# A change to a kernel

A Trainium2 kernel in Tile. Each change is traced through the code before it is run; then its result is given, and at the end why.

## The inputs

From the reference program:

~~~python
kernel_name = 'mk_cond_resid_d1_seqx_r4_8c6c49'
_drawn_inputs = setup_inputs
def setup_inputs(seed: int=0):
    np.random.seed(seed)
    _w = jnp.asarray
    def _rec_inputs():
        import jax
        import jax.numpy as jnp
        _rk = jax.random.key(seed)
        x = -0.0002928 + 1 * jax.random.normal(jax.random.fold_in(_rk, 1), (64, 64, 256), jnp.float32)
        _lenS = 64 - jax.random.randint(jax.random.fold_in(_rk, 7), (64,), 0, max(1, 64 // 4) + 1, jnp.int32)
        _lenS2 = 64 - jax.random.randint(jax.random.fold_in(_rk, 8), (64,), 0, max(1, 64 // 4) + 1, jnp.int32)
        cond_256 = -0.106481 + 1.03144 * jax.random.normal(jax.random.fold_in(_rk, 11), (64, 64), jnp.float32)
        return (x, cond_256)
    x, cond_256 = _rec_inputs()
    def _L0_cond_setup():
        import jax, jax.numpy as jnp
        import numpy as np
        TOP_K = 2
        EPS = 1e-06
        B, S, H, G, E, M = (2, 512, 256, 64, 8, 512)
        key = jax.random.key(seed)
        ks = jax.random.split(key, 16)
        s_h = 1.0 / np.sqrt(H)
        s_g = 1.0 / np.sqrt(G)
        s_m = 1.0 / np.sqrt(M)
        return {'x': jax.random.normal(ks[0], (B, S, H), jnp.float32), 'genre_embed': jax.random.normal(ks[1], (B, 1, G), jnp.float32), 'rms_w': jnp.ones((H,), jnp.float32), 'wg_W': jax.random.normal(ks[2], (H, E), jnp.float32) * s_h, 'wg_b': jnp.zeros((E,), jnp.float32), 'gg_W': jax.random.normal(ks[3], (G, E), jnp.float32) * s_g, 'gg_b': jnp.zeros((E,), jnp.float32), 'W1': jax.random.normal(ks[4], (E, H, M), jnp.float32) * s_h, 'b1': jnp.zeros((E, M), jnp.float32), 'W2': jax.random.normal(ks[5], (E, M, M), jnp.float32) * s_m, 'b2': jnp.zeros((E, M), jnp.float32), 'W3': jax.random.normal(ks[6], (E, M, H), jnp.float32) * s_m, 'b3': jnp.zeros((E, H), jnp.float32)}
    _L0_cond_all = _L0_cond_setup()
    _L0_cond_in = {k: v for k, v in _L0_cond_all.items() if k in ('rms_w', 'wg_W', 'wg_b', 'gg_W', 'gg_b', 'W1', 'b1', 'W2', 'b2', 'W3', 'b3')}
    del _L0_cond_all
    return {'x': x, 'cond_256': cond_256, 'L0_cond_rms_w': _L0_cond_in['rms_w'], 'L0_cond_wg_W': _L0_cond_in['wg_W'], 'L0_cond_wg_b': _L0_cond_in['wg_b'], 'L0_cond_gg_W': _L0_cond_in['gg_W'], 'L0_cond_gg_b': _L0_cond_in['gg_b'], 'L0_cond_W1': _L0_cond_in['W1'], 'L0_cond_b1': _L0_cond_in['b1'], 'L0_cond_W2': _L0_cond_in['W2'], 'L0_cond_b2': _L0_cond_in['b2'], 'L0_cond_W3': _L0_cond_in['W3'], 'L0_cond_b3': _L0_cond_in['b3']}
def setup_inputs(seed=0):
    import zlib
    import numpy as np
    out = dict(_drawn_inputs(seed))
    spreads = {'L0_cond_rms_w': (1.0, 0.2),
     'L0_cond_wg_b': (0.0, 0.1),
     'L0_cond_gg_b': (0.0, 0.1),
     'L0_cond_b1': (0.0, 0.32),
     'L0_cond_b2': (0.0, 0.1),
     'L0_cond_b3': (0.0, 0.1)}
    factors = {}
    for name, (base, spread) in spreads.items():
        noise = np.random.default_rng([zlib.crc32(name.encode()), seed]).standard_normal(out[name].shape)
        drawn = base * np.exp(spread * noise) if base else spread * noise
        out[name] = jnp.asarray(drawn.astype(out[name].dtype))
    for name, factor in factors.items():
        out[name] = (out[name] * factor).astype(out[name].dtype)
    return out
~~~

## The kernel

This version passes the check below. Parts that the changes do not touch are left out, as marked.

~~~python
from contextlib import ExitStack
import numpy as np
import concourse.bass as bass
import concourse.tile as tile
from concourse import mybir
from concourse.bass import ts
from concourse.masks import make_identity
from concourse._compat import with_exitstack
F32 = mybir.dt.float32
F16 = mybir.dt.float16
I32 = mybir.dt.int32
AF = mybir.ActivationFunctionType
ALU = mybir.AluOpType
AX = mybir.AxisListType
EPS = 1e-6
BIG = 3.0e38
SHAPES = [
    (5, 6, (16, 15, 14, 12, 11, 11, 10, 9)),
    (7, 2, (16, 16, 15, 12, 12, 12, 11, 10)),
    (6, 3, (16, 16, 16, 15, 14, 12, 12, 11)),
    (6, 4, (16, 16, 15, 12, 12, 12, 11, 10)),
    (7, 1, (16, 16, 16, 16, 14, 12, 12, 11)),
# ... lines 23 to 62 left out
):
    nc = tc.nc
    V = nc.vector
    P = 128
    B, S, H = x.shape
    G = cond.shape[1]
    E, _, M = W1.shape
    NT = B * S
    NI = NT // P
    TPB = 4
    NG = NI // TPB
    HC = H // P
    MC = M // P
    REP = P // B
    TOPK = 2
    NA = 8
    GA = NA // TPB
    NB = NI - NA
    BT = 128
    SQ = 32
    NPAIR = NT * TOPK
    NREST = (NPAIR - TOPK * BT + E * (BT - 1)) // BT
    NSURE = (NPAIR - E * BT) // BT
    NQ = (NSURE - 3 * E) // 4
    NP = (NSURE - E - 4 * NQ) // 2
    KN = 3
    NQT = min(q for q, _, _ in SHAPES)
    NS = len(SHAPES)
    RING = 3
    SLOTS = 4
    M2, HB = M // 2, MC // 2
    GC = 16
    NCH = TOPK * NI // GC
    xrows = x.rearrange("b s h -> (b s) h")
    orows = out.rearrange("b s h -> (b s) h")
    xr = xrows.rearrange("(p i) h -> p i h", p=P)
    our = orows.rearrange("(p i) h -> p i h", p=P)
    cwdA = tc.dram_tile([NT, E], F32, name="cwdA")
    cwdR = tc.dram_tile([NT, E], F32, name="cwdR")
    const = ctx.enter_context(tc.tile_pool(name="const", bufs=1))
    wall = ctx.enter_context(tc.tile_pool(name="wall", bufs=1))
    psum = ctx.enter_context(tc.tile_pool(name="psum", bufs=1, space=bass.MemoryType.PSUM))
    PB = [psum.tile([P, 512], F32, tag=f"pb{k}", name=f"pb{k}") for k in range(8)]
    def buf(pool, shape, name, dt=F32):
        return pool.tile(shape, dt, tag=name, name=name)
    rings = {}
    def ring(pool, shape, tag, bufs, b, dt=F32):
        if tag not in rings:
            rings[tag] = [buf(pool, shape, f"{tag}_{k}", dt) for k in range(bufs)]
        return rings[tag][b % bufs]
    rwT = const.tile([P, HC], F32, name="rwT")
    wg_in = const.tile([P, HC, E], F32, name="wg_in")
    cond_sb = const.tile([B, G], F32, name="cond_sb")
    gg_sb = const.tile([G + 2, E], F32, name="gg_sb")
    vecs = const.tile([2 * E * MC, P], F32, name="vecs")
    b3_sb = const.tile([P, E, H], F32, name="b3_sb")
    w1r = [wall.tile([P, HC, M], F32, name=f"w1r{k}") for k in range(RING)]
    w2a = wall.tile([P, E, MC, M], F32, name="w2a")
    w3r = [wall.tile([P, MC, H], F32, name=f"w3r{k}") for k in range(RING)]
    big = wall.tile([P, NG - GA, TPB, H], F32, name="big")
    bigf = big.rearrange("p j k h -> p (j k h)")
    hid = [wall.tile([P, MC, SLOTS * BT], F32, name=f"hid{k}") for k in range(2)]
    ident = const.tile([P, P], F32, name="ident")
    make_identity(nc, ident)
    nc.gpsimd.dma_start(cond_sb, cond)
    nc.gpsimd.dma_start(gg_sb[G : G + 1, :], gg_b.unsqueeze(0))
    nc.gpsimd.dma_start(gg_sb[G + 1 : G + 2, :], wg_b.unsqueeze(0))
    ones = const.tile([P, P], F32, name="ones")
    V.memset(ones, 1.0)
    ones16 = const.tile([P, P], F16, name="ones16")
    V.memset(ones16, 1.0)
    tri = const.tile([P, P], F16, name="tri")
    nc.gpsimd.affine_select(
        out=tri, in_=ones16, pattern=[[1, P]], compare_op=ALU.is_gt, fill=0.0, base=0, channel_multiplier=-1
    )
    ntri = const.tile([P, P], F16, name="ntri")
    V.memset(ntri, -1.0)
    nc.gpsimd.affine_select(
        out=ntri, in_=ntri, pattern=[[1, P]], compare_op=ALU.is_ge, fill=0.0, base=0, channel_multiplier=-1
    )
    fresh = const.tile([P, NB, E], F32, name="fresh")
    V.memset(fresh, 0.0)
    V.memset(fresh[:, :, 0:1], -BIG)
    iotx = const.tile([P, P, GC], F16, name="iotx")
    nc.gpsimd.iota(iotx, [[1, P], [0, GC]], base=0, channel_multiplier=0, allow_small_or_imprecise_dtypes=True)
    iot = const.tile([P, 1], F32, name="iot")
    nc.gpsimd.iota(iot, [[0, 1]], base=0, channel_multiplier=1, allow_small_or_imprecise_dtypes=True)
    KE = KN * E
    eidx = const.tile([P, E], F32, name="eidx")
    nc.gpsimd.iota(eidx, [[1, E]], base=0, channel_multiplier=0, allow_small_or_imprecise_dtypes=True)
    shp = const.tile([P, NS, E + 2], F32, name="shp")
    known = [
# ... lines 155 to 157 left out
    each = np.ascontiguousarray(np.broadcast_to(np.array(known, np.float32), (P, NS, E + 2)))
    nc.gpsimd.dma_start(shp, nc.inline_tensor(each, name="shapes").ap())
    whole = const.tile([P, GC, NREST], F16, name="whole")
    OFFA = NT // 2 - 4
    assert OFFA % NI >= NA
    toka = const.tile([P, NA], F32, name="toka")
    nc.gpsimd.iota(toka, [[1, NA]], base=-OFFA, channel_multiplier=NI, allow_small_or_imprecise_dtypes=True)
    both = const.tile([P, P // 2], F32, name="both")
    nc.gpsimd.tensor_tensor(both, ident[:, 0 : P // 2], ident[:, P // 2 : P], ALU.add)
    quad = const.tile([P, SQ], F32, name="quad")
    nc.gpsimd.tensor_tensor(quad, both[:, 0:SQ], both[:, SQ : 2 * SQ], ALU.add)
    idxA = const.tile([P, E], I32, name="idxA")
    idxR = const.tile([P, NREST], I32, name="idxR")
    ebt = const.tile([P, 1], I32, name="ebt")
    nex = const.tile([P, 1], I32, name="nex")
    vT = const.tile([P, 2, E, MC], F32, name="vT")
    xin = [big[:, j % (NG - GA)] for j in range(NG)]
    def load_x(j, n=1):
        k = j % (NG - GA)
        nc.sync.dma_start(
            big[:, k : k + n], xr[:, j * TPB : (j + n) * TPB, :].rearrange("p (j k) h -> p j k h", j=n)
        )
    gx = ctx.enter_context(tc.tile_pool(name="gx", bufs=1))
    def t2(name, n, dt=F32):
        return buf(gx, [P, n], name, dt)
    def t3(name, n):
        return buf(gx, [P, n, E], name)
    def te(name, dt=F32):
        return buf(gx, [P, E], name, dt)
# ... lines 187 to 196 left out
    TB = [PB[k] for k in (0, 1, 2, 5, 4)]
    def squares(i, eng):
        xi = xin[i // TPB][:, i % TPB, :]
        if eng == "A":
            nc.scalar.activation(sqs[eng], xi, AF.Square, accum_out=ss[:, i : i + 1])
        else:
            V.tensor_tensor_reduce(sqs[eng], xi, xi, 1.0, 0.0, ALU.mult, ALU.add, ss[:, i : i + 1])
    def turn(j, c, n, eng, bank):
        turn_pe(j, c, bank)
        turn_copy(n, eng, bank)
    def turn_pe(j, c, bank, ks=range(TPB)):
        for k in ks:
            nc.tensor.transpose(TB[bank][:, ts(k, P)], xin[j][:, k, ts(c, P)], ident)
    def turned(n):
        return hid[1 - n // 4][:, n % 4] if n < 8 else (qs[0] + mixA[2:])[n - 8]
    def turn_copy(n, eng, bank):
        tp, xTc = TB[bank], turned(n)
        if eng == "V":
            V.tensor_copy(xTc, tp)
        else:
            nc.scalar.copy(xTc, tp)
    def gates(c, bufs):
        for q, n in enumerate(bufs):
            nc.tensor.matmul(
                PB[3][32 * q : 32 * q + 32, :],
                lhsT=wg_sb[:, c, :],
                rhs=turned(n),
                start=c == 0,
                stop=c == HC - 1,
            )
    HT = TPB * P // 2
    def gates_2(bufs, bank, order):
        for q, c in order:
            for h in range(2):
                r = 32 * (2 * q + h)
                nc.tensor.matmul(
                    bank[r : r + 32, 0:HT],
                    lhsT=wg_sb[:, c, :],
                    rhs=turned(bufs[q][c])[:, ts(h, HT)],
                    start=c == 0,
                    stop=c == HC - 1,
                )
    def upright_2(dst):
        gtp = dst[:, 0:HT].rearrange("p (k r) -> p k r", k=2)
        for k in range(2):
            nc.tensor.transpose(gtp[:, k], gTs[:, ts(k, P)], ident)
        return gtp.rearrange("p k (q e) -> p q k e", q=4)[:, :, :, 0:E]
    def upright(bank):
        gtp = bank.rearrange("p (k r) -> p k r", k=TPB)
        for k in range(TPB):
            nc.tensor.transpose(gtp[:, k], gTs[:, ts(k, P)], ident)
        return gtp.rearrange("p k (q e) -> p q k e", q=TPB)[:, :, :, 0:E]
    def token_numbers():
        for h, b in ((0, -NT // 2), (1, 1)):
            nc.gpsimd.iota(
                tokw[ts(h, P // 2)],
                [[1, NI], [0, NREST]],
                base=b,
                channel_multiplier=NI,
                allow_small_or_imprecise_dtypes=True,
            )
    def busy(n):
        one = nc.const_aps.tensor(1.0, [P, P], F32)
        for _ in range(n):
            nc.tensor.matmul(PB[3][:, 0:P], lhsT=one, rhs=one, start=True, stop=True)
        nc.tensor.matmul(PB[3][:, 0 : P // 2], lhsT=one, rhs=one[:, 0 : P // 2], start=True, stop=True)
# ... lines 263 to 281 left out
        def over_e(self, t):
            return t.unsqueeze(2).to_broadcast([P, self.n, E])
        def over_i(self, t):
            return t.unsqueeze(1).to_broadcast([P, self.n, E])
        def along(self, t):
            return t.unsqueeze(2).to_broadcast([P, E, self.n])
# ... lines 288 to 343 left out
        def ranks(self):
            at = self.inc[:, 0 : 1 + E * self.n : self.n]
            nc.tensor.matmul(self.adj, lhsT=tri, rhs=at[:, 1:], start=True, stop=False)
            nc.tensor.matmul(self.adj, lhsT=ntri, rhs=at[:, 0:E], start=False, stop=True)
        def totals(self):
            at = self.inc[:, 0 : 1 + E * self.n : self.n]
            nc.tensor.matmul(self.tot, lhsT=ones16, rhs=at, start=True, stop=True)
        def pick(self, dst):
            V.tensor_tensor(self.pre, self.slot.unsqueeze(1).to_broadcast([P, TOPK, E, self.n]), self.ohe, ALU.mult)
            with nc.allow_low_precision(reason="one term of the sum is not 0, and ranks are exact"):
                V.tensor_reduce(dst, self.pre.rearrange("p k e i -> p k i e"), AX.X, ALU.add)
        def exps(self):
            nc.scalar.activation(self.w, self.w, AF.Exp)
            nc.scalar.activation(self.t["d2"], self.t["d2"], AF.Exp)
        def weights(self):
            den, d2 = self.t["den"], self.t["d2"]
            V.tensor_reduce(den, self.w, AX.X, ALU.add)
            V.reciprocal(den, den)
            V.tensor_tensor(d2, d2, den, ALU.mult)
        def spread(self, cwd, cw8, i0):
            by_token = [self.ohe[:, k].rearrange("p e i -> p i e") for k in range(TOPK)]
            nc.gpsimd.tensor_tensor(self.cw8, by_token[0], self.over_e(self.t["den"]), ALU.mult)
            nc.gpsimd.tensor_tensor(self.w, by_token[1], self.over_e(self.t["d2"]), ALU.mult)
            nc.gpsimd.tensor_tensor(self.cw8, self.cw8, self.w, ALU.add)
            nc.gpsimd.dma_start(cwd.rearrange("(p i) e -> p i e", p=P)[:, i0 : i0 + cw8.shape[1], :], cw8)
# ... lines 369 to 373 left out
    fills, loads, fetches, fetched = [], [], [], []
    def load_weights(e, parts=(0, 1, 2)):
        for k in parts:
            dst, src = (
                (w1r[e % RING], W1[e].rearrange("(p c) m -> p c m", c=HC)),
                (w2a[:, e], W2[e].rearrange("(c p) n -> p c n", p=P)),
                (w3r[e % RING], W3[e].rearrange("(c p) h -> p c h", p=P)),
            )[k]
            loads.append(nc.sync.dma_start(dst, src))
    left = [NA + i for i in (0, 1, 4, 5, 2, 3, 6, 7)] + list(range(NA + 8, NI))
    def some(n):
        for _ in range(n):
            squares(left.pop(0), "V")
    def first_part():
# ... lines 388 to 429 left out
        nc.tensor.transpose(cps, cond_sb, ident[:B, :B])
        pA.norm(True)
        nc.gpsimd.dma_start(cwdA.rearrange("(p i) e -> p i e", p=P)[:, NA:NI, :], cw8B[:, NA:NI, :])
        nc.scalar.copy(gTs[:, 0:HT], PB[3][:, 0:HT])
        nc.scalar.copy(condT[0:G], cps.unsqueeze(2).to_broadcast([G, B, REP]))
        turn_pe(GA, 0, 0)
        raw = upright_2(PB[4])
        nc.tensor.matmul(gps, lhsT=condT.rearrange("g b r -> g (b r)"), rhs=gg_sb, start=True, stop=True)
        chosen = pA.choose(raw, gps)
        next(chosen)
# ... lines 440 to 462 left out
        for _ in range(2):
            squares(left.pop(0), "A")
        V.scalar_tensor_tensor(
            pA.slot, pA.inc[:, 1:].rearrange("p (e i) -> p e i", e=E), -1.0, pA.along(pA.adj), ALU.add, ALU.add
# ... lines 467 to 469 left out
        GH = GC // 4
# ... lines 471 to 478 left out
                turn_pe(j0, 0, 3, [g0 // GH])
        pA.totals()
        turn_pe(j0, 0, 3, [TPB - 1])
        turn_copy(8, "A", 3)
        V.tensor_scalar(sa[:, 0:E], tabA, 0.0, float(NT), ALU.is_equal, ALU.mult)
        V.scalar_tensor_tensor(idxA, tabA, float(OFFA), sa[:, 0:E], ALU.add, ALU.add)
        V.tensor_copy(totA1, pA.tot)
        some(3)
    def other_loads():
        load_weights(1, (0,))
        tc.add_manual_dep(
            loads[2].ins,
            fetches[0].ins.name,
            mybir.DependencyInfo(mybir.DependencyClass.Sync, mybir.DependencyReason.DATA),
            reason="the first tile's rows go first",
        )
        load_weights(0, (2,))
        load_weights(1, (1,))
        load_weights(2, (0,))
        nc.sync.dma_start(b3_sb[:, 0:2], b3[0:2].unsqueeze(0).to_broadcast([P, 2, H]))
        load_weights(1, (2,))
        load_weights(2, (1,))
    def second_part():
        j0 = GA + 4
# ... lines 503 to 520 left out
    def third_part():
        nc.scalar.copy(gTs[:, 0:HT], PB[7][:, 0:HT])
        some(len(left))
    def last_upright():
        nc.scalar.copy(
            graw[:, NA + 4 * TPB : NI, :].rearrange("p (q k) e -> p q k e", q=4), upright_2(PB[6])
        )
    mms = []
    def table(n=TOPK * NI):
        while mms and mms[0][2] < n:
            lo, hi, g = mms.pop(0)
            nc.tensor.matmul(PB[7][:, 0:NREST], lhsT=lo, rhs=hi, start=(g == 0), stop=(g == TOPK * NI - 1))
    def rest():
        V.memset(pB.same[:, :, 0:1], 0.0)
        pB.norm(False)
        yield 2000
        for _ in pB.choose(None, ggate):
# ... lines 538 to 558 left out
        def across(t):
            return t.unsqueeze(1).to_broadcast([P, E, E])
        def down(t):
            return t.unsqueeze(2).to_broadcast([P, E, E])
# ... lines 563 to 667 left out
        LW, HW = P * GC // 2, NREST * GC // 2
# ... lines 669 to 688 left out
        V.scalar_tensor_tensor(sa, tab, float(NT // 2), sa, ALU.add, ALU.add)
        V.tensor_scalar(sb, tab, 0.0, float(NT), ALU.is_equal, ALU.mult)
        V.tensor_tensor(idxR, sa, sb, ALU.add)
        gather_unit(E)
# ... lines 693 to 697 left out
        V.scalar_tensor_tensor(nex, ia, fit, ib, ALU.mult, ALU.add)
        fetched.append(E)
        yield None
        pB.exps()
        yield 1000
        pB.weights()
        yield 800
        nc.gpsimd.tensor_copy(cw8B[:, 0:NA, :], pA.cw8)
        pB.spread(cwdR, cw8B, 0)
    run = ctx.enter_context(tc.tile_pool(name="run", bufs=1))
    ww, ex, cgs = {}, {}, {}
    adds = []
    def shapes():
        for k in range(NREST - NSURE + 1):
            b = 4 * NQ + 2 * NP
            arm = [(4 * i, 16) for i in range(NQ)] + [(4 * NQ + 2 * i, 8) for i in range(NP)]
            yield arm + [(b + i, 4) for i in range(NSURE + k - b)]
        for q, p, ws in SHAPES:
            arm = [(4 * i, 16) for i in range(q)]
            b = 4 * q + 2 * p
            for w in ws:
                arm.append((b, w))
                b += (w + 3) // 4
            yield arm + [(4 * q + 2 * i, 8) for i in range(p)]
    ARMS = list(shapes())
    plan = ARMS[0][0:NQT]
    def width(u):
        return BT if u < E else SQ * plan[u - E][1]
    def size(u):
        return (width(u) + BT - 1) // BT
    def paired(u):
        return size(u) > 1
    def tiles(u):
        b = u if u < E else E + plan[u - E][0]
        return list(range(b, b + size(u)))
    def turn_of(u, k):
        return (u if u < E else E + sum(size(v) for v in range(E, u))) + k
    def within(u, k):
        return slice(k * BT, min(k * BT + BT, width(u)))
    def slots(u):
        n = size(u)
        s0 = 0 if n > 2 else u * n % SLOTS
        return slice(s0, s0 + n)
    def index(b):
        return idxA[:, b : b + 1] if b < E else idxR[:, b - E : b - E + 1]
    def fetch(dst, src, b):
        return nc.gpsimd.indirect_dma_start(
            out=dst,
            out_offset=None,
            in_=src,
            in_offset=bass.IndirectOffsetOnAxis(ap=index(b), axis=0),
            bounds_check=NT - 1,
            oob_is_err=False,
        )
    xgE = buf(run, [P, max(SLOTS * H, NI * NREST // 2)], "xgE")
    tokw = xgE[:, 0 : NI * NREST // 2].bitcast(F16).rearrange("p (i t) -> p i t", i=NI)
    xgR = [
        xgE[:, 0 : SLOTS * H].rearrange("p (s h) -> p s h", h=H),
        bigf[:, NG * TPB * H - GA * TPB * H - SLOTS * H :].rearrange("p (s h) -> p s h", h=H),
    ]
    def gather(b):
        fetches.append(fetch(ring(run, [P, H], "xg", 3, b), xrows, b))
    def gather_unit(u):
        for k, b in enumerate(tiles(u)):
            fetches.append(fetch(xgR[u % 2][:, k], xrows, b))
    NCG = 16
    columns = {}
    cgR = buf(run, [P, NCG, E], "cg")
    def gather_cw(u):
        for k, b in enumerate(tiles(u)):
            cg = cgs[b] = cgR[:, turn_of(u, k) % NCG]
            columns[u] = fetch(cg, (cwdA if b < E else cwdR)[:, :], b)
    xT = buf(run, [P, HC, SLOTS, BT], "xT")
    shs = gTf.rearrange("p (s k f) -> p s k f", s=SLOTS, k=P // SQ)
    scr = [tc.dram_tile([SLOTS * P // SQ, P, HC * SQ], F32, name=f"scr{k}") for k in range(3)]
    def passing(u):
        return scr[u % 3][0 : len(tiles(u)) * P // SQ]
    def stow(u):
        nc.sync.dma_start(
            passing(u).rearrange("q r f -> r q f"),
            xgR[u % 2][:, 0 : size(u)].rearrange("r s (g f) -> r (s g) f", g=P // SQ),
        )
    def shuffle(u):
        nc.sync.dma_start(
            shs[:, slots(u)].rearrange("p s k f -> p s (k f)"),
            passing(u).rearrange("(s g) (b k) f -> (g b) s (k f)", g=P // SQ, b=SQ),
        )
    def transpose_x(u):
        bs, w, s0 = tiles(u), len(tiles(u)), slots(u).start
        if u > E:
            for k in range(w):
                V.transpose(
                    xT[:, :, s0 + k, :].rearrange("p c (b k) -> p k c b", b=SQ),
                    shs[:, s0 + k].rearrange("p k (a c) -> p k c a", a=SQ),
                )
            return
        if u < E:
            tps = [PB[4][:, c * BT : (c + 1) * BT] for c in range(HC)]
        else:
            tps = [PB[4], PB[7]]
        for c in range(HC):
            for k, b in enumerate(bs):
                g = ring(run, [P, H], "xg", 3, b) if u < E else xgR[u % 2][:, k]
                nc.tensor.transpose(tps[c][:, ts(k, BT)], g.rearrange("p (r c) -> p c r", c=HC)[:, c], ident)
            if u == E:
                (nc.scalar.copy if c else V.tensor_copy)(
                    xT[:, c, slots(u), :], tps[c].rearrange("p (s t) -> p s t", s=w)
                )
        if u < E:
            nc.scalar.copy(xT[:, :, s0, :], PB[4][:, 0 : HC * BT].rearrange("p (c t) -> p c t", c=HC))
    def arena(t, sizes):
        views, at = [], 0
        for n in sizes:
            views.append(t[:, at : at + n])
            at += n
        return views
# ... lines 814 to 826 left out
    UEA = [[PB[0], PB[1], PB[2]], [PB[4], PB[7], PB[3]]]
    def expert(u, engine):
        b = tiles(u)[0]
        _, (e,) = nc.values_load_multi_w_load_instructions(
            ebt[b - E : b - E + 1, 0:1],
            engines=[engine],
            min_val=0,
            max_val=E - 1,
            skip_runtime_bounds_check_because="a count of E - 1 comparisons",
        )
        return bass.ds(e, 1)
    QUEUES = {mybir.EngineType.SP: nc.sync, mybir.EngineType.Activation: nc.scalar}
    def stream_1(u, engine=mybir.EngineType.Activation):
        e = expert(u, engine)
        QUEUES[engine].dma_start(w1r[u % RING], W1[e].rearrange("e (p c) m -> p (e c) m", c=HC))
    def stream_3(u, engine=mybir.EngineType.Activation):
        e = expert(u, engine)
        QUEUES[engine].dma_start(w3r[u % RING], W3[e].rearrange("e (c p) h -> p (e c) h", p=P))
    def streams(u, end):
        if E < u + 2 < end:
            stream_1(u + 2)
        if E < u + 1 < end:
            stream_3(u + 1)
    def stage_1(u):
        if u < E:
            ww[u] = [w1r[u % RING], vT[:, :, u, :], w2a[:, u], w3r[u % RING]]
            return
        e = ex[u] = expert(u, mybir.EngineType.DVE)
        bb = ring(run, [P, 2, MC], "bb", 3, u)
        V.tensor_copy(bb.unsqueeze(2), vT[:, :, e])
        ww[u] = [w1r[u % RING], bb, st2, w3r[u % RING]]
    def stage_2(u):
        if u >= E:
            V.tensor_copy(st2, w2a[:, ex[u]].rearrange("p e c m -> p (e c) m"))
    def scales(u):
        for k, b in enumerate(tiles(u)):
            cw = ring(run, [P, 1], "cw", 8, turn_of(u, k))
            V.tensor_copy(cw, cgs[b][:, ex[u]])
            cgs[b] = cw
# ... lines 866 to 882 left out
    def scaled_onto(u, k, old):
        b = tiles(u)[k]
        cw = cgs.pop(b)
        bc = ring(run, [P, H], "bc", 4, turn_of(u, k))
        b3e = b3_sb[:, ex[u]].rearrange("p e h -> p (e h)")
        if old is None:
            V.tensor_scalar(bc, b3e, cw, None, ALU.mult)
        else:
            V.scalar_tensor_tensor(bc, b3e, cw, old, ALU.mult, ALU.add)
        ww[u][4][k] = (cw, bc)
    def layer1(u):
        w1, bb = ww[u][0:2]
        w = width(u)
        cols = xT[:, :, slots(u), :].rearrange("p c s t -> p c (s t)")
        for m in range(MC):
            ph = PB[m][:, 0:w]
            for c in range(HC):
                nc.tensor.matmul(
                    ph, lhsT=w1[:, c, ts(m, P)], rhs=cols[:, c, :], start=(c == 0), stop=(c == HC - 1)
                )
            nc.scalar.activation(hid[0][:, m, 0:w], ph, AF.Relu, bias=bb[:, 0, m : m + 1])
    def layer2(u, between=None):
        _, bb, w2 = ww[u][0:3]
        for n in range(MC):
            ph = PB[n][:, 2 * BT : 3 * BT]
            for m in range(MC):
                nc.tensor.matmul(
                    ph, lhsT=w2[:, m, ts(n, P)], rhs=hid[0][:, m, 0:BT], start=(m == 0), stop=(m == MC - 1)
                )
            nc.scalar.activation(hid[1][:, n, 0:BT], ph, AF.Relu, bias=bb[:, 1, n : n + 1])
            if between and n in between:
                between[n]()
    class Fast:
        def __init__(self, u, l):
            self.u, self.l, self.w = u, l, width(u) // 2
            self.U, self.X, self.A = (p[:, 0 : HB * self.w] for p in UEA[l])
            self.q = [self.tall(t[:, 0 : HB * self.w]) for t in qs[l]]
            self.k = (HC if l == 0 else MC) // 2
            mix = mixX if l == 0 else mixA
            self.t = [t[:, 0 : self.k * self.w].rearrange("p (c t) -> p c t", c=self.k) for t in mix]
        def tall(self, t):
            return t.rearrange("p (c t) -> p c t", c=HB)
        def src(self, i, j):
            c = slice(i * self.k, (i + 1) * self.k)
            if self.l:
                return hid[0][:, c, j * self.w : (j + 1) * self.w]
            i0 = slots(self.u).start * BT + j * self.w
            return xT[:, c].rearrange("p c s t -> p c (s t)")[:, :, i0 : i0 + self.w]
        def dst(self, i, j):
            return hid[self.l][:, i * HB : (i + 1) * HB, j * self.w : (j + 1) * self.w]
        def blocks(self):
            if self.l:
                return w22 + s2
            w1 = ww[self.u][0]
            n = HC // 2
            return [w1[:, 0:n, 0:M2], w1[:, n:HC, 0:M2], w1[:, n:HC, M2:M]] + s1
        def fold(self):
            a11, a12, a22, s1_, s2_, s3_, s4_ = self.blocks()
            if self.l:
                w2e = w2a[:, ex[self.u]].rearrange("p e c m -> p (e c) m")
                a21 = w2e[:, 0:HB, M2:M]
                yield
                V.tensor_copy(up2, w2e[:, :, 0:M2])
                yield
                V.tensor_copy(a22, w2e[:, HB:MC, M2:M])
            else:
                a21 = ww[self.u][0][:, 0 : HC // 2, M2:M]
            V.tensor_tensor(s1_, a21, a22, ALU.add)
            yield
            V.tensor_tensor(s2_, s1_, a11, ALU.subtract)
            yield
            V.tensor_tensor(s3_, a11, a21, ALU.subtract)
            yield
            V.tensor_tensor(s4_, a12, s2_, ALU.subtract)
            yield
        def copy_blocks(self, e, part):
            w2e = w2a[:, e].rearrange("p e c m -> p (e c) m")
            if part:
                nc.scalar.copy(a22, w2e[:, HB:MC, M2:M])
            else:
                nc.scalar.copy(up2, w2e[:, :, 0:M2])
        def sum_of(self, k):
            w2e = w2a[:, ex[self.u]].rearrange("p e c m -> p (e c) m")
            a11, a12, a21, a22 = w2e[:, 0:HB, 0:M2], w2e[:, HB:MC, 0:M2], w2e[:, 0:HB, M2:M], w2e[:, HB:MC, M2:M]
            x, y, op = {
                1: (a21, a22, ALU.add),
                2: (s2[0], a11, ALU.subtract),
                3: (a11, a21, ALU.subtract),
                4: (a12, s2[1], ALU.subtract),
            }[k]
            V.tensor_tensor(s2[k - 1], x, y, op)
        def mix(self, k):
            t, b = self.t, self.src
            d, x, y = ((0, b(0, 1), b(0, 0)), (1, b(1, 1), t[0]), (2, b(1, 1), b(0, 1)), (3, b(1, 0), t[1]))[k - 1]
            V.tensor_tensor(t[d], x, y, ALU.subtract)
# ... lines 978 to 1001 left out
        def c11(self):
            V.tensor_tensor(self.dst(0, 0), self.tall(self.A), self.q[0], ALU.add)
        def c12(self):
            V.tensor_tensor(self.dst(0, 1), self.tall(self.X), self.q[1], ALU.add)
        def c22(self):
            V.tensor_tensor(self.dst(1, 1), self.tall(self.U), self.q[2], ALU.add)
        def relu(self, n, out, src):
            nc.scalar.activation(out, src, AF.Relu, bias=ww[self.u][1][:, self.l, n : n + 1])
        def r1(self):
            for n in range(HB):
                x = hid[self.l][:, n, 0 : 2 * self.w]
                self.relu(n, x, x)
        def r22(self):
            for n in range(HB):
                x = self.dst(1, 1)[:, n]
                self.relu(HB + n, x, x)
        def r21(self):
            for n in range(HB):
                self.relu(HB + n, self.dst(1, 0)[:, n], self.tall(self.U)[:, n])
    ys = buf(run, [P, SLOTS, H], "ys")
    def y_of(u, k):
        if E - 2 <= u < E:
            return ring(run, [P, H], "xg", 3, u + 2)
        return ys[:, slots(u).start + k]
    class Wide:
        def __init__(self, u):
            self.u, h2 = u, H // 2
            w3 = ww[u][3]
            self.a = [[hid[1][:, ts(i, HB), ts(j, 2 * BT)] for j in range(2)] for i in range(2)]
            self.b = [[w3[:, ts(i, HB), ts(j, h2)] for j in range(2)] for i in range(2)]
            self.s = [t.rearrange("p (c t) -> p c t", c=HB) for t in mixA]
            homes = [graw.rearrange("p i e -> p (i e)"), cw8B.rearrange("p i e -> p (i e)")]
            homes += [t.rearrange("p k m -> p (k m)") for t in (pB.oh, pB.pr)]
            self.t = [t[:, 0 : HB * h2].rearrange("p (c h) -> p c h", c=HB) for t in homes]
            self.U, self.X, self.A = (PB[k][:, 0:H] for k in (5, 6, 3))
            self.q = [t[:, 0:H] for t in qs[1]]
        def fold(self):
            (b11, b12), (b21, b22), t = *self.b, self.t
            V.tensor_tensor(t[0], b12, b11, ALU.subtract)
            V.tensor_tensor(t[1], b22, t[0], ALU.subtract)
            V.tensor_tensor(t[2], b22, b12, ALU.subtract)
            V.tensor_tensor(t[3], b21, t[1], ALU.subtract)
        def mix(self, k):
            (a11, a21), (a12, a22), s = *self.a, self.s
            x, y, op = {
                1: (a21, a22, ALU.add),
                2: (s[0], a11, ALU.subtract),
                3: (a11, a21, ALU.subtract),
                4: (a12, s[1], ALU.subtract),
            }[k]
            V.tensor_tensor(s[k - 1], x, y, op)
        def p(self, k):
            (a11, a21), (a12, a22), s = *self.a, self.s
            (b11, b12), (b21, b22), t = *self.b, self.t
            bank, a, b, new = {
                1: (self.U, a11, b11, True),
                2: (self.A, a12, b21, True),
                3: (self.X, s[3], b22, False),
                4: (self.U, a22, t[3], False),
                5: (self.X, s[0], t[0], True),
                6: (self.U, s[1], t[1], False),
                7: (self.U, s[2], t[2], False),
            }[k]
            for j in range(2):
                for c in range(HB):
                    nc.tensor.matmul(
                        bank[:, ts(j, H // 2)],
                        lhsT=a[:, c, ts(j, P)],
                        rhs=b[:, c],
                        start=new and j == 0 and c == 0,
                        stop=j == 1 and c == HB - 1,
                        skip_group_check=True,
                    )
            if k in (1, 5, 6):
                nc.scalar.copy(self.q[(1, 6, 5).index(k)], self.X if k == 5 else self.U)
        def y(self, j, i):
            return ys[:, 2 * j : 2 * j + 2, ts(i, H // 2)]
        def c(self, j, i):
            bank, q = {(0, 0): (self.A, 0), (0, 1): (self.X, 1), (1, 1): (self.U, 2), (1, 0): (self.U, None)}[j, i]
            src = bank.rearrange("p (k h) -> p k h", k=2)
            if q is None:
                nc.scalar.copy(self.y(j, i), src)
            else:
                V.tensor_tensor(self.y(j, i), src, self.q[q].rearrange("p (k h) -> p k h", k=2), ALU.add)
    def sums(u, k):
        bank, part = {1: (u % 2, 0), 4: (k // 2, k % 2)}.get(size(u), (k % 2, k // 2))
        return PB[5 + bank][:, ts(part, H)]
    def layer3(u, which=None, order=range(MC)):
        w3 = ww[u][3]
        for k in which or range(size(u)):
            for i, n in enumerate(order):
                cols = within(u, k)
                nc.tensor.matmul(
                    sums(u, k)[0 : cols.stop - cols.start], lhsT=hid[1][:, n, cols], rhs=w3[:, n, :], start=(i == 0), stop=(i == MC - 1)
                )
    def layer3_of(u, ns):
        w3 = ww[u][3]
        for n in ns:
            nc.tensor.matmul(
                sums(u, 0)[0:BT], lhsT=hid[1][:, n, 0:BT], rhs=w3[:, n, :], start=(n == 0), stop=(n == MC - 1)
            )
    def rows(u, k):
        cols = within(u, k)
        return cols.stop - cols.start
    def narrow(u, k):
        return size(u) == 3 and k == 2 and rows(u, k) <= 2 * SQ
    def parts_of(u, k):
        w3, cols, n = ww[u][3], within(u, k), rows(u, k)
        apart = P // n
        for c in range(MC):
# ... lines 1112 to 1114 left out
                lhsT=hid[1][:, c, cols],
                rhs=w3[:, c, :],
                start=(c < apart),
                stop=(c >= MC - apart),
            )
        nc.scalar.copy(y_of(u, k), sums(u, k))
    def joined(u, k):
        n = rows(u, k)
        nc.tensor.matmul(sums(u, k)[0:n], lhsT=(quad if n == SQ else both), rhs=y_of(u, k), start=True, stop=True)
    def give(u, which=None, summed=False, written=False):
        bs, cws = tiles(u), ww[u][4]
        if u not in given:
            given[u] = 0
            adds.append([])
        for k in which or range(size(u)):
            b = bs[k]
            cw, bc = cws[k]
            n = within(u, k).stop - k * BT
            y = y_of(u, k)
            src = y if summed else sums(u, k)
            V.scalar_tensor_tensor(y[0:n], src[0:n], cw[0:n], bc[0:n], ALU.mult, ALU.add)
            add = nc.gpsimd.indirect_dma_start(
                out=orows,
                out_offset=bass.IndirectOffsetOnAxis(ap=index(b)[0:n], axis=0),
                in_=y[0:n],
                in_offset=None,
                bounds_check=NT - 1,
                oob_is_err=False,
                **({} if written else {"compute_op": ALU.add}),
            )
            if reads and not written:
                tc.declare_no_dep(add.ins, reads[0].ins, reason="the tiles of a unit are of one expert: no token twice")
            if b < E:
                for f in fills[1:]:
                    tc.declare_no_dep(add.ins, f.ins, reason="the first E tiles hold tokens of the first part alone")
            behind = list(adds[-2]) if len(adds) > 1 else [fills[0]]
            if b >= E and not behind_fills:
                behind += fills[1:]
                behind_fills.append(b)
            for a in adds[-1]:
                tc.declare_no_dep(add.ins, a.ins, reason="the tiles of a unit are of one expert: no token twice")
            for a in behind:
                tc.add_manual_dep(
                    add.ins,
                    a.ins.name,
                    mybir.DependencyInfo(mybir.DependencyClass.Sync, mybir.DependencyReason.DATA),
                    reason="a token's row is read and written back",
                )
            adds[-1].append(add)
            given[u] += 1
        if given[u] == len(bs):
            ww.pop(u)
    given = {}
    reads = []
    behind_fills = []
    NF = 4
    def head_step(u, more):
        if u + 3 < E:
            gather(u + 3)
        for k in range(3 * u, min(3 * u + 3, E)):
            gather_cw(k)
        table(GC * (NCH - 1) * (u == E - 2))
        layer1(u)
        if u == 0:
            load_weights(u + RING, (0,))
            fills.append(nc.sync.dma_start(our[:, 0:NA, :], xr[:, 0:NA, :]))
            load_weights(u + RING - 1, (2,))
            load_weights(u + RING, (1,))
# ... lines 1183 to 1188 left out
        else:
            transpose_x(u + 1)
            stage_1(u + 1)
            if u == E - 2:
                while not fetched:
                    more(1000000)
            elif u != 2:
# ... lines 1196 to 1214 left out
            scaled(0, "A")
        if u == E - 2:
            stream_3(E, mybir.EngineType.SP)
            fill(1)
            stream_1(E + 1, mybir.EngineType.SP)
            stow(E + 1)
            shuffle(E + 1)
            give(u - 2)
        if u >= 1 and u != E - 3:
            give(u - 1)
        if u == E - 3:
            stream_1(E, mybir.EngineType.SP)
            fill(0)
    def fill(k):
        i = NA + k * (NB // NF)
        f = nc.sync.dma_start(our[:, i : i + NB // NF, :], xr[:, i : i + NB // NF, :])
        for a in sum(adds, []):
            tc.declare_no_dep(f.ins, a.ins, reason="the first E tiles hold tokens of the first part alone")
        if k == NF - 1:
            tc.add_manual_dep(
                f.ins,
                columns[E].ins.name,
                mybir.DependencyInfo(mybir.DependencyClass.Sync, mybir.DependencyReason.DATA),
                reason="the weight columns of the first unit go first",
            )
        fills.append(f)
    def fetches_of(u, last):
        far = E + 1 < u + 2 < last
        if far:
            gather_unit(u + 2)
            stow(u + 2)
        return far
    def step(u, last):
        far = fetches_of(u, last)
        if u == last:
            old = xgR[u % 2][:, 0]
            reads.append(fetch(old, orows, tiles(u - 1)[0]))
        if u < last:
            layer1(u)
            if u >= E:
                streams(u, last)
            stage_2(u)
        if u + 1 < last:
            gather_cw(u + 1)
        if u - 1 >= E:
            scales(u - 1)
        if u < last:
            scaled(u - 1)
        if u + 1 < last:
            stage_1(u + 1)
            if u + 1 > E:
                transpose_x(u + 1)
        folds = iter(())
        if u == E - 1:
# ... lines 1269 to 1275 left out
        if u == last:
            ww[u - 1].append({})
            for k in reversed(range(size(u - 1))):
                scaled_onto(u - 1, k, None if k else old)
                layer3(u - 1, [k], (2, 3, 0, 1) if 2 * k * BT >= width(u - 1) else range(MC))
                give(u - 1, [k], written=k == 0)
            reads.clear()
            return
        layer3(u - 1)
        if u == E - 1:
            stream_1(E + 2, mybir.EngineType.SP)
            stream_3(E + 1, mybir.EngineType.SP)
            fill(2)
        give(u - 1)
        for _ in folds:
            pass
    def step_fast(u, last):
        if u == E:
            transpose_x(u)
        far = fetches_of(u, last)
        follows = u + 1 < last
        if follows:
            gather_cw(u + 1)
        if u == E:
            fill(3)
        f, g = Fast(u, 0), Fast(u, 1)
        staged = g.fold()
        fast_next = follows and paired(u + 1)
        nf = Fast(u + 1, 0) if fast_next else None
        n = size(u - 1)
        if u == E:
            scaled(u - 1, "A")
            layer3_of(u - 1, range(HB))
            f.p(1)
# ... lines 1310 to 1326 left out
            g.mix(1)
            give(u - 1)
            g.mix(2)
            g.mix(3)
# ... lines 1331 to 1334 left out
        elif size(u - 1) == SLOTS:
# ... lines 1336 to 1339 left out
            before.r22()
            e = expert(u, mybir.EngineType.Activation)
            g.copy_blocks(e, 0)
            for k in (1, 2, 3):
# ... lines 1344 to 1391 left out
        else:
# ... lines 1393 to 1441 left out
            for k in thin:
                joined(u - 1, k)
            if last_ and not thin:
                layer3(u - 1, last_)
            g.mix(4)
            if last_:
                give(u - 1, last_)
        if follows:
            transpose_x(u + 1)
# ... lines 1451 to 1458 left out
        g.p(7)
        if not fast_next:
            g.c22()
            g.r22()
# ... lines 1463 to 1467 left out
    def steps(u0, u1, last):
        for u in range(u0, u1):
            if u < last and paired(u):
                step_fast(u, last)
            else:
                step(u, last)
                if u < last:
                    layer2(u)
            if u == last - 2:
                nc.gpsimd.drain()
    CUT = E + NQT - 2
    ENGS = (
        mybir.EngineType.SP,
        mybir.EngineType.PE,
        mybir.EngineType.DVE,
        mybir.EngineType.Activation,
        mybir.EngineType.Pool,
    )
    with tc.manual_schedule():
# ... lines 1487 to 1491 left out
        gather(2)
        pA.spread(cwdA, pA.cw8, 0)
        other = rest()
        def routing(ns):
            while ns > 0:
                c = next(other, None)
                if c is None:
                    break
                ns -= c
# ... lines 1501 to 1505 left out
        for u in range(E - 1, CUT):
            if u == CUT - 2:
                _, (arm,) = nc.values_load_multi_w_load_instructions(
                    nex[0:1, 0:1],
                    min_val=0,
                    max_val=len(ARMS) - 1,
                    skip_runtime_bounds_check_because="the number of a shape of the tail",
                )
            elif u == CUT - 1:
                tc.switch_hint({e: arm for e in ENGS}, len(ARMS), "tail")
            steps(u, u + 1, E + NQT + 1)
    kept = (ww, ex, cgs, given)
    state = [{k: list(v) if isinstance(v, list) else v for k, v in d.items()} for d in kept]
    done = [list(a) for a in adds]
    for k in tc.Switch(arm, len(ARMS), hint="tail"):
        for d, old in zip(kept, state):
            d.clear()
            d.update({b: list(v) if isinstance(v, list) else v for b, v in old.items()})
        adds[:] = [list(a) for a in done]
        plan[:] = ARMS[k]
        last = E + len(plan)
        with tc.manual_schedule():
            steps(CUT, last + 1, last)
_INS = [
# ... lines 1530 to 1532 left out
_OUTS = [((64, 64, 256), "float32")]
def kernel(**inputs):
    import numpy as _np
    import concourse.bacc as _bacc
    import concourse.tile as _tile
    from concourse import mybir as _mybir
    from concourse.bass_utils import run_bass_kernel_spmd as _run
    nc = _bacc.Bacc("TRN2", target_bir_lowering=False, num_devices=1)
    arrays, args = {}, []
    for name in _INS:
        a = _np.ascontiguousarray(inputs[name])
        arrays[f"in_{name}_dram"] = a
        args.append(nc.dram_tensor(f"in_{name}_dram", a.shape, _mybir.dt.from_np(a.dtype), kind="ExternalInput").ap())
    for i, (shape, dtype) in enumerate(_OUTS):
        dt = _mybir.dt.from_np(_np.dtype(dtype))
        args.append(nc.dram_tensor(f"out_{i}_dram", shape, dt, kind="ExternalOutput").ap())
    with _tile.TileContext(nc) as tc:
        kernel_body(tc, *args)
    r = _run(nc, [arrays], core_ids=[0])
    got = tuple(r.results[0][f"out_{i}_dram"] for i in range(len(_OUTS)))
    return got[0]
~~~

## The check

Each version is built for the chip and then run in the instruction-level simulator with its race detector on. The run must end, and the outputs must be finite and agree with the reference within bounds. A version can fail by a data race, a semaphore race, a deadlock, NaN or inf, wrong values, a read of memory that it has not written, or a refusal by the build. The simulator fills memory that was never written with NaN and refuses most reads of bytes that still belong to an earlier tile. Tile gives a tile its slot at its first write; tiles of one tag take their slots in the order in which the code first writes them, while other ready work may be reordered; a deadlock over slots is found when the kernel is built. The race detector takes semaphore waits and drains, with what follows from them, as order. Queue order serves between TensorE's matmuls and transposes, except in the row-tile case below; on another engine it does not order a compute instruction's write after an earlier compute instruction's read, whatever the distance. It also counts as data races, when nothing orders them, two engines on one PSUM bank and 32-partition quadrant, reads included; two matmuls from different row tiles of one tiling mode into one bank and quadrant; and two Pool instructions in which different Q7 cores both read or both write the same 16 partitions, the cores being counted from each operand's start partition. A wait on an engine's compute instruction covers its earlier compute instructions. Most reads of SBUF or PSUM bytes last written under another tensor's name are refused, padding included.

## Change 1, to the kernel above

~~~diff
--- before.py
+++ after.py
@@ -170,6 +170,7 @@
     idxR = const.tile([P, NREST], I32, name="idxR")
     ebt = const.tile([P, 1], I32, name="ebt")
     nex = const.tile([P, 1], I32, name="nex")
+    shut = const.tile([P, 1], F32, name="shut")
     vT = const.tile([P, 2, E, MC], F32, name="vT")
     xin = [big[:, j % (NG - GA)] for j in range(NG)]
     def load_x(j, n=1):
@@ -485,12 +486,13 @@
         V.tensor_copy(totA1, pA.tot)
         some(3)
     def other_loads():
+        sent = nc.gpsimd.memset(shut, 0.0)
         load_weights(1, (0,))
         tc.add_manual_dep(
             loads[2].ins,
-            fetches[0].ins.name,
+            sent.ins.name,
             mybir.DependencyInfo(mybir.DependencyClass.Sync, mybir.DependencyReason.DATA),
-            reason="the first tile's rows go first",
+            reason="the first tile's rows are asked for first",
         )
         load_weights(0, (2,))
         load_weights(1, (1,))
@@ -761,12 +763,11 @@
         for k, b in enumerate(tiles(u)):
             fetches.append(fetch(xgR[u % 2][:, k], xrows, b))
     NCG = 16
-    columns = {}
     cgR = buf(run, [P, NCG, E], "cg")
     def gather_cw(u):
         for k, b in enumerate(tiles(u)):
             cg = cgs[b] = cgR[:, turn_of(u, k) % NCG]
-            columns[u] = fetch(cg, (cwdA if b < E else cwdR)[:, :], b)
+            fetch(cg, (cwdA if b < E else cwdR)[:, :], b)
     xT = buf(run, [P, HC, SLOTS, BT], "xT")
     shs = gTf.rearrange("p (s k f) -> p s k f", s=SLOTS, k=P // SQ)
     scr = [tc.dram_tile([SLOTS * P // SQ, P, HC * SQ], F32, name=f"scr{k}") for k in range(3)]
@@ -1121,11 +1122,9 @@
     def joined(u, k):
         n = rows(u, k)
         nc.tensor.matmul(sums(u, k)[0:n], lhsT=(quad if n == SQ else both), rhs=y_of(u, k), start=True, stop=True)
-    def give(u, which=None, summed=False, written=False):
+    def give(u, which=None, summed=False, written=False, held=None):
         bs, cws = tiles(u), ww[u][4]
-        if u not in given:
-            given[u] = 0
-            adds.append([])
+        given.setdefault(u, 0)
         for k in which or range(size(u)):
             b = bs[k]
             cw, bc = cws[k]
@@ -1133,38 +1132,47 @@
             y = y_of(u, k)
             src = y if summed else sums(u, k)
             V.scalar_tensor_tensor(y[0:n], src[0:n], cw[0:n], bc[0:n], ALU.mult, ALU.add)
-            add = nc.gpsimd.indirect_dma_start(
-                out=orows,
-                out_offset=bass.IndirectOffsetOnAxis(ap=index(b)[0:n], axis=0),
-                in_=y[0:n],
-                in_offset=None,
-                bounds_check=NT - 1,
-                oob_is_err=False,
-                **({} if written else {"compute_op": ALU.add}),
-            )
-            if reads and not written:
-                tc.declare_no_dep(add.ins, reads[0].ins, reason="the tiles of a unit are of one expert: no token twice")
-            if b < E:
-                for f in fills[1:]:
-                    tc.declare_no_dep(add.ins, f.ins, reason="the first E tiles hold tokens of the first part alone")
-            behind = list(adds[-2]) if len(adds) > 1 else [fills[0]]
-            if b >= E and not behind_fills:
-                behind += fills[1:]
-                behind_fills.append(b)
-            for a in adds[-1]:
-                tc.declare_no_dep(add.ins, a.ins, reason="the tiles of a unit are of one expert: no token twice")
-            for a in behind:
-                tc.add_manual_dep(
-                    add.ins,
-                    a.ins.name,
-                    mybir.DependencyInfo(mybir.DependencyClass.Sync, mybir.DependencyReason.DATA),
-                    reason="a token's row is read and written back",
-                )
-            adds[-1].append(add)
+            if held is None:
+                send(u, b, y, n, written)
+            else:
+                held.append((u, b, y, n, written))
             given[u] += 1
         if given[u] == len(bs):
             ww.pop(u)
+    def send(u, b, y, n, written):
+        if u not in opened:
+            opened[u] = True
+            adds.append([])
+        add = nc.gpsimd.indirect_dma_start(
+            out=orows,
+            out_offset=bass.IndirectOffsetOnAxis(ap=index(b)[0:n], axis=0),
+            in_=y[0:n],
+            in_offset=None,
+            bounds_check=NT - 1,
+            oob_is_err=False,
+            **({} if written else {"compute_op": ALU.add}),
+        )
+        if reads and not written:
+            tc.declare_no_dep(add.ins, reads[0].ins, reason="the tiles of a unit are of one expert: no token twice")
+        if b < E:
+            for f in fills[1:]:
+                tc.declare_no_dep(add.ins, f.ins, reason="the first E tiles hold tokens of the first part alone")
+        behind = list(adds[-2]) if len(adds) > 1 else [fills[0]]
+        if b >= E and not behind_fills:
+            behind += fills[1:]
+            behind_fills.append(b)
+        for a in adds[-1]:
+            tc.declare_no_dep(add.ins, a.ins, reason="the tiles of a unit are of one expert: no token twice")
+        for a in behind:
+            tc.add_manual_dep(
+                add.ins,
+                a.ins.name,
+                mybir.DependencyInfo(mybir.DependencyClass.Sync, mybir.DependencyReason.DATA),
+                reason="a token's row is read and written back",
+            )
+        adds[-1].append(add)
     given = {}
+    opened, held = {}, []
     reads = []
     behind_fills = []
     NF = 4
@@ -1221,7 +1229,7 @@
             shuffle(E + 1)
             give(u - 2)
         if u >= 1 and u != E - 3:
-            give(u - 1)
+            give(u - 1, held=held if u == E - 2 else None)
         if u == E - 3:
             stream_1(E, mybir.EngineType.SP)
             fill(0)
@@ -1230,13 +1238,6 @@
         f = nc.sync.dma_start(our[:, i : i + NB // NF, :], xr[:, i : i + NB // NF, :])
         for a in sum(adds, []):
             tc.declare_no_dep(f.ins, a.ins, reason="the first E tiles hold tokens of the first part alone")
-        if k == NF - 1:
-            tc.add_manual_dep(
-                f.ins,
-                columns[E].ins.name,
-                mybir.DependencyInfo(mybir.DependencyClass.Sync, mybir.DependencyReason.DATA),
-                reason="the weight columns of the first unit go first",
-            )
         fills.append(f)
     def fetches_of(u, last):
         far = E + 1 < u + 2 < last
@@ -1256,6 +1257,8 @@
             stage_2(u)
         if u + 1 < last:
             gather_cw(u + 1)
+        while held:
+            send(*held.pop(0))
         if u - 1 >= E:
             scales(u - 1)
         if u < last:
@@ -1286,18 +1289,20 @@
             stream_1(E + 2, mybir.EngineType.SP)
             stream_3(E + 1, mybir.EngineType.SP)
             fill(2)
-        give(u - 1)
+        give(u - 1, held=held if u == E - 1 else None)
         for _ in folds:
             pass
     def step_fast(u, last):
         if u == E:
             transpose_x(u)
         far = fetches_of(u, last)
+        if u == E:
+            fill(3)
+        while held:
+            send(*held.pop(0))
         follows = u + 1 < last
         if follows:
             gather_cw(u + 1)
-        if u == E:
-            fill(3)
         f, g = Fast(u, 0), Fast(u, 1)
         staged = g.fold()
         fast_next = follows and paired(u + 1)
@@ -1514,7 +1519,7 @@
             elif u == CUT - 1:
                 tc.switch_hint({e: arm for e in ENGS}, len(ARMS), "tail")
             steps(u, u + 1, E + NQT + 1)
-    kept = (ww, ex, cgs, given)
+    kept = (ww, ex, cgs, given, opened)
     state = [{k: list(v) if isinstance(v, list) else v for k, v in d.items()} for d in kept]
     done = [list(a) for a in adds]
     for k in tc.Switch(arm, len(ARMS), hint="tail"):
~~~

### Trace

1. Hunks in order.
   - A new const tile `shut`, [P, 1] F32.
   - `other_loads` gains `sent = nc.gpsimd.memset(shut, 0.0)`; the manual dependency of `loads[2]` moves from `fetches[0]` to `sent`.
   - `columns` goes; `gather_cw` calls `fetch` without keeping the result.
   - `give` gains `held`; opening a list in `adds` and issuing the scatter move to `send`, keyed by `opened`.
   - `opened, held = {}, []` are created.
   - `head_step(E-2)` holds unit E-3's scatter.
   - `fill(3)` loses its wait on `columns[E]`.
   - `step` flushes `held` after `gather_cw(u + 1)`, and at u = E-1 holds unit E-2.
   - `step_fast` moves `fill(3)` up and flushes `held` before `gather_cw`.
   - `kept` gains `opened`.

2. `shut`. The memset writes 4 bytes per partition of SBUF on Pool, which is legal; nothing reads it. All 128 partitions are written, each Q7 core its own 16, and no other instruction names those bytes. The growth is one small padded slot, so no space sum is made.

3. Can `loads[2]` on SP and the memset on Pool block each other? `sent` is created before `load_weights(1, (0,))`. The old code named `fetches[0]` at this point, so the first gather was already traced. If `loads[2]` is the load just made or any earlier one, is the edge backward? Parts of `first_part` and the call site are left out, so the count of earlier loads is not visible. The reason text and the index suggest two earlier loads (the parts of expert 0), making `loads[2]` the load of W1[1]. Nothing printed gives the memset an input, so it waits only for Pool's queue. The old edge needed the same Pool queue to reach the gather. No new cycle appears.

4. What went with the wait on `fetches[0]`? Issue of the gather is not its completion, so the load and the gather can now be in flight together. The gather writes xg slot 0 from `xrows`; the load writes `w1r[1]` from `W1`. Source and destination are disjoint. Any earlier user of `w1r[1]` is covered by Tile's own tracking, since no `declare_no_dep` names a load. A transpose through `transpose_x(0)` reads xg slot 0 and waits for the gather itself.

5. `columns[E]` and fill(3). The fill copies `xr[:, i...]` to `our[:, i...]`; the fetch reads `cwdR` and writes `cgR`. No byte is shared. The consumer `V.tensor_copy(cw, cgs[b][:, ex[u]])` has its own data dependency on the fetch. The removed wait was for priority only. Other printed uses of `columns` are all removed.

6. Unit E-3 = 5 (E = 8). In `head_step(6)`, `give(4)` sends directly, then `give(5, held=held)` writes y by `V.scalar_tensor_tensor`. `y_of(5, 0)`: 5 < E-2 = 6, so it is `ys` slot 5 % 4 = 1. The tuple holds (5, 5, y, 128, False). The flush is in `step(7)` after `gather_cw(8)`. Could slot 1 be rewritten in between? Printed writers of `ys` are `y_of` users and `Wide`; the next `give` is for unit 6, whose y is in xg. So the delayed DMA reads unit 5's values. Its wait on the STT is tracked, because the DMA is traced after it.

7. Unit 6: `give(u - 1, held=held if u == E - 1 else None)` at u = 7. y is `ring(..., 6 + 2)`, slot 8 % 3 = 2. Slot 2's last gather is b = 5, because `gather(u + 3)` ends at b = 7 (slot 1), and b = 6 uses slot 0. Unit 7's y is 9 % 3 = 0. In `step_fast(8)`, before the flush, come `transpose_x(8)`, which reads `xgR` and writes `xT`, then `fetches_of`, which fills and stows `xgR[0]`, then fill(3). None touches xg slot 2. `cw` and `bc` were consumed by the STT at once and are not in the tuple.

8. Does `adds` stay in unit order? `opened` is tested in `send`, so its order is the send order: 4 in `head_step(6)`, 5 in `step(7)` before unit 6 is given, 6 at the top of `step_fast(8)` before `give(u - 1)` for unit 7, then unit 8 in the next step. `behind = list(adds[-2])` therefore names 4 for 5, 5 for 6, 6 for 7. The Trainium skill's DMA page says an accumulate reads its destination and writes it later, and that only the semaphore wait orders two; each successive pair keeps that wait. The first send still finds one list and takes `fills[0]`.

9. Fills against the delayed scatters. At unit 5's send the list is fills[0], fill(0), fill(1); `b < E` declares no dependency with `fills[1:]`. fill(2) comes later in `step(7)` and excludes the adds in `sum(adds, [])`, unit 5's among them. fill(3) now precedes unit 6's add in the trace, and that add's loop over `fills[1:]` names fill(3). Without order, are the rows apart? fill k starts at `NA + k * (NB // NF)`, so it writes positions i >= NA, while the first E tiles come from `toka`, which covers i in 0..NA-1. Disjoint rows. A slot with no token gets an index raised by NT and is dropped by `bounds_check=NT - 1`.

10. Does unit 8 wait for all fills? Its first add comes in the step after fill(3). `behind_fills` is empty, so `behind += fills[1:]` covers fill(0) to fill(3). Later units are ordered behind that unit. Within unit 8 only its first issued add names the fills. Pool holds the wait, and its later DMAs are issued behind it on that same queue; `send` keeps this code and this order.

11. Pool order in `step_fast(8)`: the gather for unit 10, then unit 6's add waiting for unit 5's add, then `gather_cw(9)`. Unit 5's add waits for an STT and for unit 4's add, all earlier in the trace. `gather_cw(9)` writes cg positions 12 to 15 of 16 while unit 8 holds 8 to 11, given four tiles each. There is neither a cycle nor a clash.

12. Names and arms. `give`'s parameter `held` shadows the list only inside `give`; `head_step` and `step` pass the outer list, and `held.pop(0)` mutates without rebinding. `given.setdefault(u, 0)` precedes `given[u] += 1`. With `opened` in `kept`, each arm starts from the saved keys, matching `adds[:]` restored from `done`: unit CUT-1, sent first inside an arm, opens a list anew in every arm. A bool passes through the copying unchanged. `held` is empty from `step_fast(8)` on. In `last` steps `written` and `reads` reach `send` on the direct path, before `reads.clear()`.

13. Weighing. No step reached a failure. The riskiest new access is unit 6's delayed scatter out of xg slot 2 beside fill(3); it closes on `return ring(run, [P, H], "xg", 3, u + 2)` with no later gather into that slot, and on `for f in fills[1:]` over disjoint rows. The remaining doubt is the left-out parts of `first_part`, `step` and `head_step`. The forecast is that the version passes.

Verdict before the run: it passes the check (chance of passing: 84 in 100).

### Result

The version passed the check. It also gave the right result on a Trainium2 chip.

## Why change 1 passed

A near version failed with a data race:

~~~text
RaceCondition: Single-core race (core 0)
READ(out_0_dram) without proper synchronization with prior op WRITE(out_0_dram) that updates DMASW7_49 to 368, but this READ only waited on DMASW7_49 >= 352. Both are SDMA packets (numbered per (queue, engine) ring, over the whole run, in the order their producers registered them): prior is packet #159 on SWDGE queue 0 (qPoolDynamic) engine 0; current is packet #166 on SWDGE queue 0 (qPoolDynamic) engine 15: different SDMA engines of one queue, and nothing but a waited semaphore orders packets across engines. Remedy: wait the earlier DMA's semaphore before issuing the later one, or keep every  [cut]
[cut]
~~~

From that version to this one:

~~~diff
--- before.py
+++ after.py
@@ -1142,5 +1142,5 @@
     def send(u, b, y, n, written):
         if u not in opened:
-            opened.append(u)
+            opened[u] = True
             adds.append([])
         add = nc.gpsimd.indirect_dma_start(
@@ -1173,5 +1173,5 @@
         adds[-1].append(add)
     given = {}
-    opened, held = [], []
+    opened, held = {}, []
     reads = []
     behind_fills = []
@@ -1520,5 +1520,5 @@
                 tc.switch_hint({e: arm for e in ENGS}, len(ARMS), "tail")
             steps(u, u + 1, E + NQT + 1)
-    kept = (ww, ex, cgs, given)
+    kept = (ww, ex, cgs, given, opened)
     state = [{k: list(v) if isinstance(v, list) else v for k, v in d.items()} for d in kept]
     done = [list(a) for a in adds]
~~~

The easiest place to break was the trace state that the kernel restores for each arm of `tc.Switch`. `send` opens a list in `adds` only for `if u not in opened`. Each arm resets `adds[:] = [list(a) for a in done]`, so `opened` must go back with it. The line that does this is `kept = (ww, ex, cgs, given, opened)`, with `opened` a dict that `d.clear()` and `d.update(...)` can restore.

In the near version `opened` was a list outside `kept`. After the first arm it still named unit CUT-1 and the later units, while `adds` had been cut back. In the next arm no list was opened for them. Their scatters joined the list of unit CUT-2. `for a in adds[-1]` then removed the dependencies between units that may share tokens, and `adds[-2]` named only unit CUT-3.

The message fits: a READ of `out_0_dram` waited for `DMASW7_49 >= 352` where the prior WRITE brings it to 368, one completion of 16 short. The pair is likely two accumulating scatters of different units in a later arm; the message does not name them. The deciding rule, that one queue does not order DMAs across its SDMA engines and only a waited semaphore does, stands in both the message and the Trainium skill's DMA page.

The trace in hindsight. Step 12 decided it: with `opened` in `kept`, unit CUT-1 "opens a list anew in every arm", which is what the near version lacked. Step 8 supplies why this matters, since `list(adds[-2])` is the wait between successive units. Step 13 ranks another access, unit 6's delayed scatter, as riskiest. Step 3 rests on left-out lines of `first_part` and on a guess that two loads precede. The result settles for the checker that the new edge makes no cycle, and that the left-out parts named in step 13 hide no fault it reports.

To carry over. When a change adds trace-time state that decides which dependencies are declared or dropped, check that every arm of a switch restores it together with the lists it guards.
